# A change to a kernel

A Trainium2 kernel in raw Bass. Each change is traced through the code before it is run; then its result is given, and at the end why.

## The inputs

From the reference program:

~~~python
kernel_name = 'mk_flamingo_gated_d4_seqx_r8_5a9088'
~~~

The reference program's inputs, by name, type and shape:

~~~text
x: float32 [4, 512, 128]
ctx_1024: float32 [4, 77, 128]
mask_Bx1x1xS2_bk0: bool [4, 1, 1, 77]
mask_BxSxS2_bf0: bool [4, 512, 77]
g_xattn: float32 [4]
g_ffn: float32 [4]
L0_xattn_Wq: float32 [128, 128]
L0_xattn_bq: float32 [128]
L0_xattn_Wk: float32 [128, 128]
L0_xattn_bk: float32 [128]
L0_xattn_Wv: float32 [128, 128]
L0_xattn_bv: float32 [128]
L0_xattn_Wo: float32 [128, 128]
L0_xattn_bo: float32 [128]
L0_ffn_w1s: float32 [128, 512]
L0_ffn_w2s: float32 [128, 512]
L0_ffn_w3s: float32 [512, 128]
L0_ffn_W1: float32 [8, 128, 512]
L0_ffn_W2: float32 [8, 128, 512]
L0_ffn_W3: float32 [8, 512, 128]
L0_ffn_Wg: float32 [128, 8]
L1_xattn_Wq: float32 [128, 128]
L1_xattn_Wk: float32 [128, 128]
L1_xattn_Wv: float32 [128, 128]
L1_xattn_Wo: float32 [128, 128]
L1_xattn_rel_bias: float32 [16, 32]
L1_ffn_router_DE: float32 [128, 8]
L1_ffn_w1_eDF: float32 [8, 128, 352]
L1_ffn_w3_eDF: float32 [8, 128, 352]
L1_ffn_w2_eFD: float32 [8, 352, 128]
L1_ffn_ws1_DF: float32 [128, 352]
L1_ffn_ws3_DF: float32 [128, 352]
L1_ffn_ws2_FD: float32 [352, 128]
L2_xattn_wQ_w: float32 [1024, 128]
L2_xattn_wQ_b: float32 [1024]
L2_xattn_wK_w: float32 [1024, 128]
L2_xattn_wK_b: float32 [1024]
L2_xattn_wV_w: float32 [1024, 128]
L2_xattn_wV_b: float32 [1024]
L2_xattn_wOut_w: float32 [128, 1024]
L2_xattn_wOut_b: float32 [128]
L2_ffn_W_exp: float32 [128, 512]
L2_ffn_b_exp: float32 [512]
L2_ffn_up_weights: float32 [9, 256, 2, 2]
L2_ffn_up_bias: float32 [512]
L2_ffn_down_weights: float32 [9, 256, 2, 2]
L2_ffn_W_con: float32 [512, 128]
L2_ffn_b_con: float32 [128]
L2_ffn_down_bias: float32 [128]
L3_xattn_Wq: float32 [128, 128]
L3_xattn_Wkv: float32 [256, 128]
L3_xattn_Wout: float32 [128, 128]
L3_ffn_router_w: float32 [128, 16]
L3_ffn_gate_w: float32 [16, 128, 128]
L3_ffn_up_w: float32 [16, 128, 128]
L3_ffn_down_w: float32 [16, 128, 128]
~~~

## The kernel

This version passes the check below. Parts that the changes do not touch are left out, as marked.

~~~python
import numpy as np
import concourse.bass as bass
from concourse import mybir
from contextlib import ExitStack
P = 128
B, S, SK, D = 4, 512, 77, 128
TOKENS = B * S
TILES = TOKENS // P
QT = S // P
GROUPS = TILES // 4
BK = B * SK
HG = 8
UW = HG * SK
CHUNKS = tuple(min(c, UW - P) for c in range(0, UW, P))
# ... lines 15 to 26 left out
HID = 512
# ... lines 28 to 38 left out
def shape_constants():
# ... lines 40 to 46 left out
    c["row_head"] = ((row[:, :, None] // SK == np.arange(HG)) & (row >= seen)[:, :, None]).astype(np.float32).reshape(P, NC * HG)
# ... lines 48 to 68 left out
def flamingo_kernel(nc, d, out):
# ... lines 70 to 73 left out
    with ctx:
# ... lines 75 to 84 left out
        keys = sb("keys", B * 16 * SK)
        ctxT = sb("ctxT", BK)
# ... lines 87 to 93 left out
        half_heads = sb("half_heads", HG)
        row_head = sb("row_head", NC * HG)
# ... lines 96 to 119 left out
        row_max = [sb(f"row_max{s}", HG) for s in range(4)]
        row_sum = [sb(f"row_sum{s}", HG) for s in range(4)]
        row_inv = [sb(f"row_inv{s}", HG) for s in range(4)]
        probs = [sb(f"probs{s}", UW) for s in range(2)]
# ... lines 124 to 145 left out
        r = {n: region_r[:, k * NR:(k + 1) * NR] for k, n in enumerate(
            ("logit", "a", "b", "hot1", "hot2", "tot1", "tot2", "scan1", "scan2", "prob"))}
        r_bf = [sb(f"r_bf{k}", NR, bf16) for k in range(2)]
        rc = {n: sb(f"rc_{n}", NR) for n in ("rev", "step", "carry")}
        slot_no = sb("slot_no", CHOICE_TILES[3] * 16)
        r_m = {n: sb(f"rm_{n}", 16) for n in ("m1", "m2", "m3", "nt", "cum", "base", "w1", "w2", "sum", "pf", "kp", "sr",
                                                "sr1", "sr2", "cum0", "cum1", "first0", "first1", "both0", "both1", "later")}
        pos = [sb(f"pos{k}", TILES, i32) for k in range(2)]
        expert_f = sb("expert_f", ROUTED_TILES[3])
        expert_of = sb("expert_of", ROUTED_TILES[0], i32)
        digits = sb("digits", ROUTED_TILES[3])
        up_fold = sb("up_fold", HID)
        down_fold = region_a[:, 9 * 1536 - HID:]
        zeros = y_out[0]
        psum = ctx.enter_context(nc.psum_tensor("psum", [P, 8 * BANK], f32))
        def bank(n, a=0, b=BANK, parts=P):
            return psum[0:parts, n * BANK + a:n * BANK + b]
        sorted_in = [nc.dram_tensor(f"sorted_in{c}", (CHOICE_TILES[3] * P, D), f32).ap() for c in range(2)]
        sorted_out = {l: [nc.dram_tensor(f"sorted_out{l}_{c}", (n * P, D), f32).ap() for c in range(CHOICES[l])]
                      for l, n in CHOICE_TILES.items()}
        rel_dram = nc.dram_tensor("rel_dram", (16, DELTAS), f32)
        s = {n: sem(n) for n in (
            "phase_done", "keys_in", "values_in", "queries_in", "outs_in", "buckets_in", "loaded_rest", "zeros_set", "slots_zeroed", "kv_psum", "kT_ready",
            "rel_stored", "bias_first", "bias_loaded", "reloaded", "xn_ready", "xnT_psum", "xnT_sbuf", "qT_psum",
            "qT_sbuf", "rope_step", "scores_psum", "scores_prep", "row_max_done", "scores_shifted", "probs_ready",
            "probs_inverted", "probs_scaled", "probsT_psum", "probsT_sbuf", "out_psum", "out_inverted", "out_scaled",
            "outT_psum", "outT_sbuf", "proj_psum", "x_new", "stats_done", "mask2_copied", "dve_chain", "pool_chain",
            "logits_psum", "rank_psum", "hots_ready", "pos_ready", "weights_ready", "scattered", "scattered_second", "up_psum",
            "act_ready", "hid_ready", "y_psum", "y_taken", "bfly_loaded", "stored",
            "v_taken", "repeated", "tables_loaded", "x_loaded", "experts_loaded", "rel_psum",
            "rel_evac", "v2_taken", "k2_taken", "wq_ones", "vw_taken_v", "vw_taken_a", "keys_taken_v", "keys_taken_a",  "rstd_ready", "var_ready", "mean_var_done",
            "fold_psum", "bias_masked", "bv_ready", "tanh_ready", "x_biased", "vw_first", "vw_rest", "gate_ready", "softmax_done",
            "combined", "layer_rstd", "keys_set_v", "keys_set_a", "fold_taken", "half_heads_set", "down_moved", "router_in", "nmr_ready", "xn2_ready", "rT_psum", "rT_sbuf", "gated", "experts_ready", "bias_ready")}
        xin_loaded = [sem(f"xin_loaded{k}") for k in range(2)]
        bfly_weights = [sem(f"bfly_weights{k}") for k in range(2)]
        gathered = [sem(f"gathered{g}") for g in range(GROUPS)]
        y_stored = [sem(f"y_stored{k}") for k in range(2)]
        def pairs(eng, n, body, first=1):
            n_pairs, last = (n + 1) // 2, 1 + n % 2
            for i in range(first):
                body(i)
            with eng.Fori(first, n_pairs - last) as i:
                body(i)
            for i in range(n_pairs - last, n_pairs):
                body(i)
        def exists(t, n):
            return 0 <= t < n if isinstance(t, int) else True
        ENGINES = 5
        def phase_end(eng, no):
            eng.drain().then_inc(s["phase_done"], 1)
            eng.wait_ge(s["phase_done"], ENGINES * no)
        def ends(no):
            return barriers[no] > (barriers[no - 1] if no else 0)
        ATT = {l: dict(layer=l, units=1 if l == 3 else 2) for l in range(4)}
        FFN = {0: dict(E=8, F=HID, act=ACT.Gelu), 1: dict(E=8, F=352, act=ACT.Silu),
               2: dict(E=0, F=HID, act=ACT.Gelu), 3: dict(E=16, F=128, act=ACT.Silu)}
        STREAMED = (0, 1, 3)
        phases, barriers = [], []
        for l in range(4):
            if l < 3:
                phases.append(("keys", l, 0))
            phases.append(("attention", l, 0))
            if l < 2:
                phases += [("shared", l, 0), ("routed", l, 0), ("shared", l, 1)]
            else:
                phases.append(("router", l, 0))
                phases += [("dense", l, 0)] if l == 2 else [("routed", l, 0), ("combine", l, 0)]
        for kind, l, part_ in phases:
            before = barriers[-1] if barriers else 0
            joined = kind == "attention" or (kind == "router" and l == 2) or kind == "shared" or (kind == "routed" and l < 2) or kind == "keys" or kind == "dense" \
                or (kind in ("router", "routed") and l == 3)
            barriers.append(before if joined else before + 1)
        UNIT = {0: 1, 1: 1, 3: 4}
# ... lines 219 to 225 stand in the diff
        totals, at = {k: 0 for k in s}, []
        totals |= {f"{name}{k}": 0 for name in ("xin_pairs", "y_pairs") for k in range(2)}
        for kind, l, part in phases:
            at.append(dict(totals))
            if kind == "attention":
                units = TILES * ATT[l]["units"]
                for k in ("xn_ready", "xnT_psum", "xnT_sbuf"):
                    totals[k] += TILES
                if l != 2:
                    for k in ("qT_psum", "qT_sbuf", "out_psum", "out_inverted", "out_scaled", "outT_psum", "outT_sbuf"):
                        totals[k] += TILES
                for k in ("proj_psum", "x_new"):
                    totals[k] += TILES
                for k in ("mean_var_done", "rstd_ready", "stats_done") + (("nmr_ready",) if l in STREAMED else ()) + ("xn2_ready",):
                    totals[k] += TILES
                for k in ("scores_psum", "row_max_done", "probs_ready", "probsT_psum", "probsT_sbuf"):
                    totals[k] += units
                if l < 2:
                    totals["scores_shifted"] += units
                if l in (1, 2):
                    totals["scores_prep"] += units
                if l == 1:
                    totals["bias_masked"] += TILES
                if l == 0:
                    totals["x_biased"] += TILES
                if l == 2:
                    for k in ("probs_inverted", "probs_scaled"):
                        totals[k] += units
                    totals["mask2_copied"] += TILES
                if l == 3:
                    totals["rope_step"] += 2 * TILES
            if kind == "router" and l == 2:
                totals["xnT_psum"] += GROUPS
                totals["xnT_sbuf"] += GROUPS
                totals["x_biased"] += TILES - 3
            if (kind == "shared" and part == 0) or (kind == "router" and l == 3):
                totals["rT_psum"] += 2
                totals["rT_sbuf"] += 2
                totals["logits_psum"] += 1
            if kind in ("shared", "dense"):
                groups = len(group_range(kind, part, l))
                jobs = groups * len(chunks(FFN[l]["F"]))
                for k in ("up_psum", "hid_ready") + (("act_ready",) if kind != "dense" else ()):
                    totals[k] += jobs
                for k in ("y_psum", "x_new"):
                    totals[k] += groups
            if kind == "keys" and l != 3:
                totals["mean_var_done"] += 1 if l == 0 else 2
            if kind == "dense":
                for k in ("mean_var_done", "rstd_ready"):
                    totals[k] += TILES
                totals["stats_done"] += TILES
            if kind == "routed":
                n = ROUTED_TILES[l] // UNIT[l]
                for k in ("xnT_psum", "xnT_sbuf", "weights_ready", "up_psum", "act_ready", "hid_ready", "y_psum", "y_taken"):
                    totals[k] += n
                for k in range(2):
                    totals[f"xin_pairs{k}"] += (n + 1 - k) // 2
                    totals[f"y_pairs{k}"] += (n + 1 - k) // 2
        scatters_before, n_scat = {}, 0
        for l in (0, 1, 3):
            scatters_before[l] = n_scat
            n_scat += TILES
        up_w = {0: region_a[:, 0:9 * 1024], 1: region_b[:, 0:9 * 704], 3: region_b[:, 0:16 * 256]}
        down_w = {0: region_a[:, 9 * 1024:9 * 1536], 1: region_b[:, 9 * 704:9 * 1088], 3: region_b[:, 4096:4096 + 16 * 128]}
        xnT_of = {0: region_c[:, 2880:2880 + TILES * P], 1: region_a[:, 3328:3328 + TILES * P],
                  2: region_a[:, 4096:4096 + TILES * P], 3: region_c[:, 0:TILES * P]}
        xn_of = {l: xn_all[:, :] for l in range(3)} | {3: keys[:, 2464:2464 + TILES * D]}
        LAG = {0: 4, 1: 4, 3: 4}
        hidT_of = {0: keys[:, 0:4096], 1: keys[:, 0:4096], 2: region_c[:, 0:4096]}
        up_now = {l: [(region_r if l < 3 else region_a[:, 7168:9216])[:, k * 1024:(k + 1) * 1024] for k in range(2)] for l in (0, 1, 3)}
        wide = [region_a[:, 4096 + k * 512:4096 + (k + 1) * 512] for k in range(6)]
        slots_over = region_a[:, 9216:9216 + CHOICE_TILES[3] * 16]
        ffn_in = {0: xin, 1: xin, 3: wide[0:2]}
        ffn_inT = {0: xnT, 1: xnT, 3: wide[2:4]}
        ffn_out = {0: y_out, 1: y_out, 3: wide[4:6]}
        extra = {0: region_c[:, 0:2 * UW], 1: region_a[:, 6656:6656 + 2 * UW], 2: region_c[:, 0:2 * UW]}
        P_SLOTS = {l: [probs[0][:, :], probs[1][:, :], e[:, 0:UW], e[:, UW:2 * UW]] for l, e in extra.items()}
        P_SLOTS[3] = P_SLOTS[0][0:2]
        values = {0: region_b, 1: region_a[:, 9216:13312], 3: region_a}
        vw_keys = region_a[0:SK, 0:B * 16 * D]
        vw = region_b[:, 0:B * 2 * NC * D]
        def vw_group(j):
            b, g = j // 4, j % 4
            return vw_keys.rearrange("p (b f i h e) -> p b f i h e", b=B, f=2, h=2, e=D)[:, b, g // 2, :, g % 2, :]
        repeated = region_r[:, 0:B * UW]
# ... lines 312 to 315 left out
        bias1_masked = [region_a[:, 512 + k * 2 * UW:512 + (k + 1) * 2 * UW] for k in range(2)]
        mask1_add = region_a[:, 512 + 4 * UW:512 + 4 * UW + BK]
# ... lines 318 to 333 left out
        key_loads = [
            (ctxT[:, :], d["ctxT"]), (wk[:, :], d["L0_xattn_Wk"]), (heads8[:, :], d["heads8"]),
            (cols[:, 1:2], d["L0_xattn_bk"].rearrange("(p a) -> p a", a=1))]
        value_loads = [(row_head[:, :], d["row_head"]), (wv[:, :], d["L0_xattn_Wv"])]
        query_loads = [
            (ident[:, :], d["ident"]), (wq[:, :], d["L0_xattn_Wq"]),
            (cols[:, 0:1], d["L0_xattn_bq"].rearrange("(p a) -> p a", a=1)),
            (gates_in[:, 0:4], rows("g_xattn").to_broadcast([P, 4])),
            (gates_in[:, 4:8], rows("g_ffn").to_broadcast([P, 4])),
# ... lines 343 to 347 left out
        x_loads = [(x[:, g * 512:(g + 1) * 512].rearrange("p (t e) -> p t e", e=D),
                    d["x"][g * 512:(g + 1) * 512, :].rearrange("(t p) e -> p t e", p=P)) for g in range(GROUPS)]
        rest_loads = expert_loads(0, ("L0_ffn_w1s", "L0_ffn_w2s", "L0_ffn_w3s"), ("L0_ffn_W1", "L0_ffn_W2", "L0_ffn_W3"))
        rest_loads += [
            (mask1_raw[:, :], d["mask1"].to_broadcast([P, BK])),
# ... lines 353 to 362 left out
        early_loads = {
            0: [(ctxT[:, :], d["ctxT_backwards"]), (wk[:, :], d["L1_xattn_WkT"]), (wv[:, :], d["L1_xattn_WvT"])],
            1: [(ctxT[:, :], d["ctxT"])],
# ... lines 366 to 371 left out
        late_loads = {
            0: [(wq[:, :], d["L1_xattn_WqT"]), (wo[:, :], d["L1_xattn_WoT"])],
            1: [(wkT2, d["L2_xattn_WkT"]), (wvT2, d["L2_xattn_WvT"]),
                (dense_bias[0], rows("L2_ffn_b_con").to_broadcast([P, D])), (dense_bias[1], rows("L2_ffn_down_bias").to_broadcast([P, D])),
# ... lines 376 to 383 left out
        RELOADED_1 = 16 * (len(early_loads[0]) + len(late_loads[0]))
# ... lines 385 to 391 left out
        VJ = B
# ... lines 393 to 415 left out
        def _(sp):
# ... lines 417 to 425 left out
            for no, (kind, l, sub) in enumerate(phases):
                z = at[no]
                if kind == "keys" and l == 0:
# ... lines 429 to 433 left out
                    for c in range(2):
                        sp.dma_start(sorted_in[c].rearrange("(t p) e -> p t e", p=P),
                                     zeros[:, :].rearrange("p (a e) -> p a e", a=1).to_broadcast([P, CHOICE_TILES[3], D]))\
                            .then_inc(s["slots_zeroed"], 16)
                    continue
                if kind == "attention":
                    if l == 0:
                        sp.wait_ge(s["kv_psum"], KV[1]["kv_psum"])
                    if l == 1:
                        sp.wait_ge(s["kv_psum"], KV[2]["kv_psum"])
                        sp.wait_ge(s["repeated"], 2)
# ... lines 445 to 447 left out
                    for dst, src in early_loads[l]:
                        sp.dma_start(dst, src).then_inc(s["reloaded"], 16)
                    reloads += len(early_loads[l])
                    sp.wait_ge(s["reloaded"], 16 * reloads)
# ... lines 452 to 457 left out
                if kind == "router" or (kind == "shared" and sub == 0):
# ... lines 459 to 462 left out
                    for dst, src in late_loads[l]:
                        sp.dma_start(dst, src).then_inc(s["reloaded"], 16)
# ... lines 465 to 471 left out
                if (kind == "shared" and sub == 1) or kind == "dense":
                    sp.wait_ge(s["reloaded"], 16 * reloads)
# ... lines 474 to 480 left out
                if kind == "keys" and l == 2:
                    from_keys = vw_keys.rearrange("p (b u h e) -> p b u h e", b=B, u=2, e=D)
                    to_chunks = vw.rearrange("p (b u c e) -> p b u c e", b=B, u=2, e=D)
                    for b0, b1 in ((0, 1), (1, B)):
                        sp.wait_ge(s["vw_taken_v"], 2 * b1)
                        sp.wait_ge(s["vw_taken_a"], 2 * b1)
                        for h in range(HG):
# ... lines 488 to 527 left out
                if kind == "combine":
                    for g in range(GROUPS):
# ... lines 530 to 534 left out
            sp.wait_ge(s["stored"], 16 * GROUPS)
        def scores(k):
            two = psum[:, 2 * k * BANK:(2 * k + 2) * BANK].rearrange("p (a c) -> p a c", a=2)
            return two[:, :, 0:UW // 2].rearrange("p a (h k) -> p a h k", k=SK)
        def by_head(ap):
            return ap.rearrange("p (a h k) -> p a h k", a=2, k=SK)
        def over_keys(ap):
            return ap.rearrange("p (a h o) -> p a h o", a=2, o=1).to_broadcast([P, 2, HG // 2, SK])
# ... lines 543 to 546 left out
        def _(pe):
            mm, tr = nc.tensor.matmul, nc.tensor.transpose
            def keys_phase(l, z, before):
# ... lines 550 to 555 left out
                mm(bank(K_BANK[l], 0, BK), wk[:, :], ctxT[:, :], start=True, stop=True).then_inc(s["kv_psum"], 1)
                if l == 0:
                    pe.wait_ge(s["values_in"], 16 * len(value_loads))
                pe.wait_ge(s["repeated"], REPEATED[l] + 1)
                for b in range(B):
# ... lines 561 to 564 left out
                    for c in range(NC):
                        o = 2 * BANK + (b % 2) * 2 * BANK + c * D
                        last = mm(psum[:, o:o + D], repeated[:, b * UW + CHUNKS[c]:b * UW + CHUNKS[c] + P], wv[:, :], start=True, stop=True)
# ... lines 568 to 583 left out
            def last_keys():
                for n, w in enumerate((wk, wks)):
                    mm(bank(K_BANK[3] + n, 0, BK), w[:, :], ctxT[:, :], start=True, stop=True).then_inc(s["kv_psum"], 1)
            def last_values(b):
                if b == 0:
                    pe.wait_ge(s["repeated"], REPEATED[3] + 1)
                else:
                    pe.wait_ge(s["v_taken"], V_TAKEN[3] + b)
                for c in range(NC):
                    o = 4 * BANK + c * D
                    last = mm(psum[:, o:o + D], repeated[:, b * UW + CHUNKS[c]:b * UW + CHUNKS[c] + P], wv[:, :], start=True, stop=True)
                last.then_inc(s["kv_psum"], 1)
            def keys_phase2(z, before):
                pe.wait_ge(s["reloaded"], RELOADED_2)
                for j in range(16):
# ... lines 599 to 604 left out
                    mm(bank(j % 8, 0, BK), w[:, c * P:(c + 1) * P], ctxT[:, :], start=True, stop=True).then_inc(s["kv_psum"], 1)
                for j in range(B * 4):
# ... lines 607 to 632 left out
            def first_shared_up(l, no):
# ... lines 634 to 639 left out
                shared_steps("shared", 0, l, z)[0](0, 0)
            def attention_phase(l, z, no):
# ... lines 642 to 653 left out
                def score(t, h, k, kt, first_two):
# ... lines 655 to 664 left out
                    for half in range(2):
                        o = bank(2 * k + half, 0, UW // 2)
                        at_k = b * (units * UW) + h * UW + half * (UW // 2)
                        last = mm(o, q[:, :], keys[:, at_k:at_k + UW // 2], start=True, stop=True)
                    last.then_inc(s["scores_psum"], 1)
                def scores_of_both(t):
# ... lines 671 to 673 left out
                    at_k = t // QT * UW
                    for half in range(2):
                        for h in range(2):
                            rows_h = slice(64 * h, 64 * h + 64)
                            last = mm(bank(2 * h + half, 0, UW // 2), qT[t % 2][rows_h, :],
                                      keys[rows_h, at_k + half * (UW // 2):at_k + (half + 1) * (UW // 2)], start=True, stop=True)
# ... lines 680 to 698 left out
                def attend(t, h, k, first_tile):
# ... lines 700 to 713 left out
                    for i in range(NC):
# ... lines 715 to 718 left out
                        else:
                            w = HG * (HD[l] + 1)
# ... lines 721 to 749 left out
                if l == 1:
                    pe.wait_ge(s["reloaded"], RELOADED_1)
# ... lines 752 to 756 left out
                if l == 3:
                    pe.wait_ge(s["reloaded"], RELOADED_3)
# ... lines 759 to 765 left out
                if l == 3:
# ... lines 767 to 769 left out
                    pe.wait_ge(s["v_taken"], V_TAKEN[3] + B)
                    score(0, 0, 0, 0, True)
                    score(1, 0, 1, 1, True)
                elif l == 0:
                    pe.wait_ge(s["keys_set_v"], 1)
                    pe.wait_ge(s["keys_set_a"], 1)
                    pe.wait_ge(s["v_taken"], V_TAKEN[0] + B)
# ... lines 777 to 879 left out
            def router_phase(l, z):
                if l == 3:
                    return choices_tail(z)
                pe.wait_ge(s["reloaded"], RELOADED_KEYS_3)
                last_keys()
                last_values(0)
                for g in range(GROUPS):
# ... lines 887 to 895 left out
            def ranks(h, c):
# ... lines 897 to 899 left out
                for first in range(c + 1):
                    last = mm(totals_at(h, c), ones_bf[:, :], r_bf[1][:, first * RANKS + HALF - 1:(first + 1) * RANKS:HALF],
                              start=first == 0, stop=first == c)
# ... lines 903 to 921 left out
            def shared_steps(kind, part, l, z):
# ... lines 923 to 925 left out
                groups = group_range(kind, part, l)
                def up(g, c):
# ... lines 928 to 932 left out
                    if kind == "dense":
                        pe.wait_ge(s["xnT_sbuf"], z["xnT_sbuf"] - GROUPS + g + 1)
# ... lines 935 to 940 left out
                def down(g):
# ... lines 942 to 947 left out
                    if kind == "shared" and part == 1 and n == 0:
# ... lines 949 to 958 left out
            def shared_phase(kind, part, l, z):
                groups = group_range(kind, part, l)
                if not groups:
                    return
                up, down = shared_steps(kind, part, l, z)
                if kind == "shared" and part == 0:
                    routes_tail(l, z, up)
                for g in groups:
                    for c in range(len(chunks(FFN[l]["F"]))):
                        if not (kind == "shared" and part == 0 and g == 0):
# ... lines 969 to 971 left out
                    if kind == "dense" and g < GROUPS - 1:
# ... lines 973 to 996 left out
            def routed_phase(l, z):
# ... lines 998 to 1001 left out
                def normalised(t, k, first):
                    pe.wait_ge(xin_loaded[k], 16 * (z[f"xin_pairs{k}"] + (t - k) // 2 + 1) if isinstance(t, int)
                               else 16 * (z[f"xin_pairs{k}"] + 1) + (t - k) * 8)
                    if not first:
# ... lines 1006 to 1020 left out
                def down(t, k, es, first):
                    pe.wait_ge(s["hid_ready"], z["hid_ready"] + t + 1)
                    if not first:
# ... lines 1024 to 1048 left out
            for no, (kind, l, sub) in enumerate(phases):
# ... lines 1050 to 1056 left out
                elif kind in ("shared", "dense"):
# ... lines 1058 to 1063 left out
        def _(act):
            run = nc.scalar.activation
# ... lines 1066 to 1069 left out
            def repeat_context():
                run(repeated.rearrange("p (b h k) -> p b h k", b=B, k=SK),
                    ctxT[:, :].rearrange("p (b h k) -> p b h k", b=B, h=1).to_broadcast([P, B, HG, SK]), ACT.Copy).then_inc(s["repeated"], 1)
            def value_ones(l):
                hd = HD[l]
                v = values[l][:, 0:B * ATT[l]["units"] * NC * HG * (hd + 1)].rearrange("p (b c h w) -> p b c h w", b=B, h=HG, w=hd + 1)
                for b in range(B):
                    run(v[:, b, :, :, hd].rearrange("p (u c) h -> p u c h", c=NC),
                        row_head[:, :].rearrange("p (u c h) -> p u c h", u=1, h=HG).to_broadcast([P, ATT[l]["units"], NC, HG]), ACT.Copy)
            def key_heads(l):
                act.wait_ge(s["kT_ready"], REPEATED[l] + 1)
                n, sel = {0: (HG, half_heads), 1: (16, heads8), 3: (8, heads16)}[l]
                for h in range(n):
                    last = run(keys[:, 0:B * n * SK].rearrange("p (b h k) -> p b h k", b=B, k=SK)[:, B // 2:, h, :],
                               kT[:, B // 2 * SK:].rearrange("p (b k) -> p b k", k=SK), ACT.Copy, scale=sel[:, h:h + 1])
                last.then_inc(s["keys_set_a"], 1)
            def keys_phase(l, z):
                if l == 2:
                    for j in range(8):
                        act.wait_ge(s["kv_psum"], z["kv_psum"] + 8 + j + 1)
                        run(kT2[:, j * BK:(j + 1) * BK], bank(j, 0, BK), ACT.Identity, bias=colk2[:, 8 + j:9 + j]).then_inc(s["k2_taken"], 1)
                    for j in range(1, B * 4, 2):
                        act.wait_ge(s["kv_psum"], z["kv_psum"] + 16 + j + 1)
                        run(vw_group(j), bank(j % 8, parts=SK).rearrange("p (i e) -> p i e", e=D), ACT.Copy).then_inc(s["vw_taken_a"], 1)
                    for h in range(1, 16, 2):
                        act.wait_ge(s["kv_psum"], z["kv_psum"] + 32 + h + 1)
                        run(keys[:, :].rearrange("p (b h k) -> p b h k", b=B, k=SK)[:, :, h, :],
                            bank(h % 8, 0, BK).rearrange("p (b k) -> p b k", k=SK), ACT.Copy, scale=0.125).then_inc(s["keys_taken_a"], 1)
# ... lines 1098 to 1100 left out
                if l == 0:
                    repeat_context()
# ... lines 1103 to 1107 left out
                if l == 1:
                    act.wait_ge(s["fold_psum"], 1)
                    run(down_fold[:, :], bank(7), ACT.Copy).then_inc(s["fold_taken"], 1)
                if l == 0:
                    act.wait_ge(s["layer_rstd"], LAYER_RSTD[0] + 1)
                    for t in range(2):
                        run(xin[t][:, :], x[:, t * D:(t + 1) * D], ACT.Identity, scale=rstd[:, t:t + 1], bias=minus_mean[:, t:t + 1])\
# ... lines 1115 to 1117 left out
                    run(tanh_g[:, :], gates_in[:, :], ACT.Tanh).then_inc(s["tanh_ready"], 1)
                    run(rel_by_delta[:, 0:BANK], bank(6, 0, BANK, parts=16), ACT.Copy).then_inc(s["rel_evac"], 1)
                    run(rel_by_delta[:, BANK:DELTAS], bank(7, 0, DELTAS - BANK, parts=16), ACT.Copy).then_inc(s["rel_evac"], 1)
            def attention_phase(l, z):
                units = ATT[l]["units"]
                def normalised(t, k):
                    act.wait_ge(s["xnT_psum"], z["xnT_psum"] + t + 1)
                    run(xnT[k][:, :], bank(MIX, 0, D), ACT.Copy).then_inc(s["xnT_sbuf"], 1)
                def queries(t, k):
# ... lines 1127 to 1129 left out
                    if l == 0:
                        run(qT[k][:, :], bank(MIX, D, 2 * D), ACT.Identity, bias=cols[:, 0:1]).then_inc(s["qT_sbuf"], 1)
                    else:
                        run(qT[k][:, :], bank(MIX, D, 2 * D), ACT.Copy).then_inc(s["qT_sbuf"], 1)
                def exps(t, h, k):
                    if l < 2:
                        act.wait_ge(s["scores_shifted"], z["scores_shifted"] + t * units + h + 1)
                        run(P_SLOTS[l][k], P_SLOTS[l][k], ACT.Exp).then_inc(s["probs_ready"], 1)
# ... lines 1138 to 1141 left out
                    for i in range(HG):
                        sums = {"accum_out": row_sum[k][:, i:i + 1]} if l == 2 else {}
                        last = run(P_SLOTS[l][k][:, i * SK:(i + 1) * SK], bank(2 * (k % 2) + i // 4, (i % 4) * SK, (i % 4 + 1) * SK), ACT.Exp,
                                   bias=row_max[k][:, i:i + 1], **sums)
                    last.then_inc(s["probs_ready"], 1)
                def probs_copy(t, h, k):
                    act.wait_ge(s["probsT_psum"], z["probsT_psum"] + t * units + h + 1)
                    last = run(probsT[k][:, :], psum[:, TRANSPOSED:TRANSPOSED + TW], ACT.Copy)
                    if l in STREAMED and h == 0 and t >= LAG[l]:
                        u2 = t - LAG[l]
                        last = run(xnT_of[l][:, u2 * P:(u2 + 1) * P], psum[:, TRANSPOSED + TW:TRANSPOSED + TW + P], ACT.Copy)
                    last.then_inc(s["probsT_sbuf"], 1)
                def out_copy(t):
                    act.wait_ge(s["outT_psum"], z["outT_psum"] + t + 1)
                    run(outT[:, :], bank(MIX, 3 * D, 4 * D) if l == 3 else bank(MIX, 2 * D, 3 * D), ACT.Copy).then_inc(s["outT_sbuf"], 1)
                def layer_norm(t, k):
# ... lines 1158 to 1161 left out
                    run(xin[k][:, :], x[:, t * D:(t + 1) * D], ACT.Identity, scale=rstd[:, t:t + 1], bias=minus_mean[:, t:t + 1])\
# ... lines 1163 to 1218 left out
                                layer_norm(t + 3, 1 - k)
                            if l in STREAMED and exists(t - 3, TILES):
                                second_norm(l, t - 3, z)
                            if exists(t + 1, TILES):
                                exps(t + 1, 1, 3 - 2 * k)
                for i in range(TILES // 2):
                    body(i)
                if l == 3:
                    out_copy(TILES - 2)
                if l in STREAMED:
                    second_norm(l, TILES - 3, z)
                    if l < 2:
                        second_norm(l, TILES - 2, z)
                if l != 2:
                    out_copy(TILES - 1)
            def second_norm(l, t, z):
                if l == 0 and t == 0:
                    act.wait_ge(s["rel_stored"], 16)
                act.wait_ge(s["nmr_ready"], z["nmr_ready"] + t + 1)
                run(xn_of[l][:, t * D:(t + 1) * D], x[:, t * D:(t + 1) * D], ACT.Identity, scale=rstd[:, t:t + 1], bias=minus_mean[:, t:t + 1])\
                    .then_inc(s["xn2_ready"], 1)
            def gate(l):
                act.wait_ge(s["hots_ready"], HOTS[l] + 1)
                run(r_m["kp"][:, :], r_m["m3"][:, :], ACT.Sigmoid).then_inc(s["gate_ready"], 1)
            def gate_rows(t):
                if t == 0:
                    act.wait_ge(s["gate_ready"], 1)
                rows_t = xn_all[:, t * D:(t + 1) * D]
                run(rows_t, rows_t, ACT.Copy, scale=r_m["kp"][:, t:t + 1]).then_inc(s["gated"], 1)
            def router_phase(l, z, attention_z):
                if l == 3:
                    for a, b in ((TILES - 4, TILES - 2), (TILES - 2, TILES)):
                        done = a > TILES - 4
                        if done:
                            second_norm(l, TILES - 2, attention_z)
                            second_norm(l, TILES - 1, attention_z)
                        act.wait_ge(s["rT_psum"], z["rT_psum"] + done + 1)
                        run(xnT_of[3][:, a * P:b * P], bank(5, P, (1 + b - a) * P), ACT.Copy).then_inc(s["rT_sbuf"], 1)
                    act.wait_ge(s["softmax_done"], 1)
                    run(r["prob"], r["prob"], ACT.Exp).then_inc(s["softmax_done"], 1)
                    return
                repeat_context()
                for g in range(GROUPS):
                    act.wait_ge(s["xnT_psum"], z["xnT_psum"] + g + 1)
                    run(xnT_of[l][:, g * 512:(g + 1) * 512], bank(7 - g % 2), ACT.Copy).then_inc(s["xnT_sbuf"], 1)
            def shared_phase(kind, part, l, z, no):
                cs = chunks(FFN[l]["F"])
                C = len(cs)
                groups = group_range(kind, part, l)
                tail = kind == "shared" and part == 0
                if kind == "shared" and part == 1 and l == 0:
                    act.wait_ge(s["down_moved"], 1)
                for g in groups:
                    for c, (c0, cn) in enumerate(cs):
                        n = g - groups[0]
                        j = n * C + c
                        h = ((n % 2) * C + c) * 512
                        if tail and l == 1 and 3 <= j < 7:
                            if j == 3:
                                gate(l)
                            for t in range(4 * (j - 3), 4 * (j - 2)):
                                gate_rows(t)
                        act.wait_ge(s["up_psum"], z["up_psum"] + j + 1)
                        run(hidT_of[l][0:cn, h:h + 512], bank(j % 2, parts=cn), FFN[l]["act"])\
                            .then_inc(s["hid_ready" if kind == "dense" else "act_ready"], 1)
                        if kind == "dense" and j == 1:
                            value_ones(3)
                        if kind == "dense" and j == 7:
                            key_heads(3)
                        if tail and j == 0:
                            act.wait_ge(s["rT_psum"], z["rT_psum"] + 1)
                            run(xnT_of[l][:, (TILES - 4) * P:(TILES - 1) * P], bank(5, P, 4 * P), ACT.Copy).then_inc(s["rT_sbuf"], 1)
                        if tail and j == 1:
# ... lines 1292 to 1302 stand in the diff
                x_T, y = ffn_inT[l], ffn_out[l]
                def normalised(t, k):
                    act.wait_ge(s["xnT_psum"], z["xnT_psum"] + t + 1)
                    run(x_T[k][:, :], bank(7, 0, U * D), ACT.Copy).then_inc(s["xnT_sbuf"], 1)
                def activate(t, k):
                    act.wait_ge(s["up_psum"], z["up_psum"] + t + 1)
                    for parts, a, b in hidden_parts(l):
                        last = run(hid[k][0:parts, a:b], bank(k, a, b, parts=parts), FFN[l]["act"])
                    last.then_inc(s["act_ready"], 1)
                def take_y(t, k, first_two):
                    act.wait_ge(s["y_psum"], z["y_psum"] + t + 1)
                    if not first_two:
                        act.wait_ge(y_stored[k], 16 * (z[f"y_pairs{k}"] + (t - k) // 2) if isinstance(t, int) else 16 * z[f"y_pairs{k}"] + (t - k) * 8)
                    run(y[k][:, :], bank(6, 0, U * D), ACT.Copy).then_inc(s["y_taken"], 1)
                normalised(0, 0)
                normalised(1, 1)
                activate(0, 0)
                def body(i):
                    for k in range(2):
                        t = 2 * i + k
                        if not exists(t, n):
                            continue
                        if exists(t + 2, n):
                            normalised(t + 2, k)
                        if exists(t + 1, n):
                            activate(t + 1, 1 - k)
                        take_y(t, k, isinstance(t, int) and t < 2)
                pairs(act, n, body)
            for no, (kind, l, sub) in enumerate(phases):
                z = at[no]
                if kind == "keys":
                    keys_phase(l, KV[l])
                elif kind == "attention":
                    attention_phase(l, z)
                elif kind == "router":
                    router_phase(l, z, at[no - 1])
                elif kind in ("shared", "dense"):
                    shared_phase(kind, sub, l, z, no)
                elif kind == "routed":
                    routed_phase(l, z)
                if ends(no):
                    phase_end(act, barriers[no])
        @block.vector
        def _(dve):
            tt, copy = nc.vector.tensor_tensor, nc.vector.tensor_copy
            links = [0]
            def link(instruction):
                links[0] += 1
                instruction.then_inc(s["dve_chain"], 1)
                dve.wait_ge(s["dve_chain"], links[0])
            nc.vector.memset(zeros[:, :], 0.0)
            nc.vector.memset(ones_bf[:, :], 1.0)
            nc.vector.memset(ones_row[:, :], 1.0)
            nc.vector.memset(ones16[:, :], 1.0)
            nc.vector.memset(minus_half[:, :], -0.5)
            nc.vector.memset(masked2[:, :], MASKED_L2).then_inc(s["zeros_set"], 1)
            def x_tile(t):
                return x[:, ds(t * D, D)]
            def normalise(t, out_tile, first=0, end=D):
                return nc.vector.tensor_scalar(out_tile, x[:, t * D + first:t * D + end],
                                               mean_var[:, ds(2 * t, 1)], rstd[:, ds(t, 1)], ALU.subtract, ALU.mult)
            def step_over(place):
                nc.vector.memset(stepped[:, place:place + 1], 0.0)
            def tile_stats(t, k, n, streamed_n=0):
                if not (isinstance(n, int) and n < 2):
                    dve.wait_ge(s["rstd_ready"], n - 1)
                if streamed_n >= 2:
                    dve.wait_ge(s["nmr_ready"], streamed_n - 1)
                step_over(2 * k)
                nc.vector.bn_stats(tile_bn[k][:, :], x_tile(t)).then_inc(s["stats_done"], 1)
                dve.wait_ge(s["stats_done"], n + 1)
                step_over(2 * k + 1)
                nc.vector.bn_aggr(tile_mv[k][:, :], tile_bn[k][:, :]).then_inc(s["mean_var_done"], 1)
# ... lines 1376 to 1391 left out
            def add_routed(l, g, before):
                dve.wait_ge(gathered[g], 64 * (l + 1))
                if g == GROUPS - 1:
# ... lines 1395 to 1402 left out
                if g >= GROUPS - 2:
                    last.then_inc(s["mean_var_done"], 1)
            def key_blocks(l, b):
                n, sel = {0: (HG, half_heads), 1: (16, heads8), 3: (8, heads16)}[l]
                return tt(keys[:, b * n * SK:(b + 1) * n * SK].rearrange("p (h k) -> p h k", k=SK),
                          kT[:, b * SK:(b + 1) * SK].rearrange("p (h k) -> p h k", h=1).to_broadcast([P, n, SK]),
                          sel[:, :].rearrange("p (h k) -> p h k", k=1).to_broadcast([P, n, SK]), ALU.mult)
            def take_values(l, b, counted, o):
                units, hd = ATT[l]["units"], HD[l]
                w = hd + 1
                v = values[l][:, 0:B * units * NC * HG * w].rearrange("p (b u c h w) -> p b u c h w", b=B, u=units, c=NC, w=w)
                dve.wait_ge(s["kv_psum"], counted + b + 1)
                from_v = psum[:, o:o + NC * D].rearrange("p (c u h w) -> p u c h w", c=NC, u=units, w=hd)
                for u in range(units):
                    last = tt(v[:, b, u, :, :, 0:hd], from_v[:, u], row_head[:, :].rearrange("p (c h w) -> p c h w", c=NC, w=1)
                              .to_broadcast([P, NC, HG, hd]), ALU.mult)
# ... lines 1419 to 1421 left out
            def last_keys():
# ... lines 1423 to 1426 left out
                for table, n, o in ((rope_cos, 0, k3), (rope_sin, 1, rot)):
                    c = table[:, 0:SK].rearrange("p (b k) -> p b k", b=1).to_broadcast([P, B, SK])
# ... lines 1429 to 1435 left out
            def keys_phase(l, z, before):
                if l == 2:
# ... lines 1438 to 1446 left out
                    link(tt(wq3[:, :, 0:D - 1], wq3[:, :, 0:D - 1], wq3[:, :, D - 1:D].to_broadcast([P, 8, D - 1]), ALU.subtract))
                    copy(wq3[:, :, D - 1:D], colk2[:, 0:8].rearrange("p (c e) -> p c e", e=1)).then_inc(s["wq_ones"], 1)
                    for j in range(0, B * 4, 2):
# ... lines 1450 to 1453 left out
                    for h in range(0, 16, 2):
# ... lines 1455 to 1458 left out
                        nc.vector.tensor_scalar(keys[:, :].rearrange("p (b h k) -> p b h k", b=B, k=SK)[:, :, h, :],
# ... lines 1460 to 1465 left out
                if l == 0:
                    dve.wait_ge(s["keys_in"], 16 * len(key_loads))
                    tt(half_heads[:, :], heads8[:, 0:HG], heads8[:, HG:2 * HG], ALU.add).then_inc(s["half_heads_set"], 1)
                    dve.wait_ge(s["half_heads_set"], 1)
                    dve.wait_ge(s["outs_in"], 16 * len(out_loads))
                    copy(qT[0][:, :], cols[:, 2:3].to_broadcast([P, D])).then_inc(s["bv_ready"], 1)
# ... lines 1472 to 1481 left out
                for b in range(B):
# ... lines 1483 to 1493 left out
            def attention_phase(l, z):
# ... lines 1495 to 1502 left out
                def shift(t, h, p, first_ones):
# ... lines 1504 to 1508 left out
                    if l == 2:
                        if h == 0:
                            dve.wait_ge(s["mask2_copied"], z["mask2_copied"] + t + 1)
                        m = mask2_tile[p // 2][:, :].rearrange("p (a h k) -> p a h k", a=1, h=1).to_broadcast([P, 2, HG // 2, SK])
                        c = masked2[:, :].rearrange("p (a h k) -> p a h k", a=1, h=1).to_broadcast([P, 2, HG // 2, SK])
# ... lines 1514 to 1522 left out
                    if l == 1:
                        if h == 0:
                            dve.wait_ge(s["bias_masked"], z["bias_masked"] + t + 1)
                        tt(src, src, by_head(bias1_masked[t % 2][:, h * UW:(h + 1) * UW]), ALU.add)\
# ... lines 1527 to 1552 left out
                def scale_out(t, k):
# ... lines 1554 to 1556 left out
                    o = bank(OUT, 0, units * HG * w).rearrange("p (h w) -> p h w", w=w)
                    dve.wait_ge(s["out_psum"], z["out_psum"] + t + 1)
                    inv = out_inv[k][:, 0:units * HG].rearrange("p (h o) -> p h o", o=1)
# ... lines 1560 to 1563 left out
                    tt(out_n[k][:, :].rearrange("p (h w) -> p h w", w=w - 1), o[:, :, 0:w - 1],
                       inv.to_broadcast([P, units * HG, w - 1]), ALU.mult).then_inc(s["out_scaled"], 1)
# ... lines 1566 to 1693 left out
            def over_16(ap):
                return ap.rearrange("p (t e) -> p t e", e=1).to_broadcast([P, HALF, 16])
            def over_half(ap):
                return ap.rearrange("p (e t) -> p e t", t=1).to_broadcast([P, 16, HALF])
            def hot_of(h, c):
                return half_of(r[f"hot{c + 1}"], h)
            def choice_tops(h, c, t0, t1):
# ... lines 1701 to 1704 left out
                def over_n(ap):
                    return ap.rearrange("p (t e) -> p t e", e=1).to_broadcast([P, n, 16])
# ... lines 1707 to 1722 left out
            def choice_ranks(h, c):
                dve.wait_ge(s["rank_psum"], HOTS[3] + 2 * h + c + 1)
                tt(r[f"scan{c + 1}"][:, 0:RANKS], ranks_at(h, c), hot_of(h, c), ALU.mult)
                link(copy(r_m[f"both{h}" if c else f"first{h}"][:, :], totals_at(h, c)))
# ... lines 1727 to 1729 left out
            def choice_bases(h):
                over = r["b"].rearrange("p (e t) -> p e t", t=TILES)
                both = r_m[f"both{h}"][:, :].rearrange("p (e t) -> p e t", t=1).to_broadcast([P, 16, TILES])
# ... lines 1733 to 1736 left out
            def choice_places(h, c):
                a, off, pf = r["a"][:, 0:RANKS], r_m["sr"][:, :], r_m["pf"][:, 0:HALF]
                if c:
                    link(nc.vector.scalar_tensor_tensor(off, r_m["base"][:, :], float(P), r_m[f"first{h}"][:, :], ALU.mult, ALU.add))
# ... lines 1741 to 1746 left out
            def choice_experts(h):
# ... lines 1748 to 1750 left out
                link(tt(over, r_m[f"cum{h}"][:, :].rearrange("p (n e) -> p n e", n=1).to_broadcast([P, n, 16]),
# ... lines 1752 to 1776 left out
            def routes(l, z, gate_hid):
# ... lines 1778 to 1785 left out
                def over_experts(ap):
                    return ap.rearrange("p (t e) -> p t e", e=1).to_broadcast([P, TILES, E])
                def over_tiles(ap):
                    return ap.rearrange("p (e t) -> p e t", t=1).to_broadcast([P, E, TILES])
# ... lines 1790 to 1811 left out
                link(tt(over, r_m["cum"][:, 0:E].rearrange("p (n e) -> p n e", n=1).to_broadcast([P, n, E]),
# ... lines 1813 to 1816 left out
            def shared_phase(kind, part, l, z):
                cs = chunks(FFN[l]["F"])
                C = len(cs)
                groups = group_range(kind, part, l)
                def new_x(g):
# ... lines 1822 to 1824 left out
                    if kind == "dense":
                        dve.wait_ge(s["x_biased"], TILES + (4 * (g + 1) if g < GROUPS - 1 else TILES - 3))
# ... lines 1827 to 1840 left out
                tail = kind == "shared" and part == 0
# ... lines 1842 to 1884 left out
            def combine_phase(l):
                choice_weights()
                for g in range(GROUPS):
                    cols_g = slice(g * 512, (g + 1) * 512)
                    dve.wait_ge(gathered[g], 64 * 4)
                    for buf, w in ((xn_all, "w1"), (keys, "w2")):
                        y3 = buf[:, cols_g].rearrange("p (t e) -> p t e", e=D)
                        link(tt(y3, y3, r_m[w][:, 4 * g:4 * g + 4].rearrange("p (t e) -> p t e", e=1).to_broadcast([P, 4, D]), ALU.mult))
# ... lines 1893 to 1896 left out
            for no, (kind, l, sub) in enumerate(phases):
# ... lines 1898 to 1906 left out
                elif kind in ("shared", "dense"):
# ... lines 1908 to 1915 left out
        def _(pool):
# ... lines 1917 to 1927 left out
            def butterfly(src, dst_last, other, temps, weights, w_sb, rows_, stages, transposed):
                bufs = [src, other]
                def load_weights(n):
                    pool.dma_start(w_sb[n % 2], weights[stages[n], :, :, :].rearrange("(a k) i j -> a (k i j)", a=1)
                                   .to_broadcast([P, 4 * (HID // 2)])).then_inc(bfly_weights[n % 2], 16)
                load_weights(0)
                for n, stage in enumerate(stages):
# ... lines 1935 to 1943 left out
                    def weight(a, b):
                        c = 2 * b + a if transposed else 2 * a + b
                        w = w_sb[n % 2].rearrange("p (r n s c) -> p r n s c", r=1, s=st, c=4)[:, :, :, :, c]
                        return w.to_broadcast([P, rows_, nb, st]) if rows_ > 1 else w
# ... lines 1948 to 1953 left out
            def up_butterfly():
                first, second, first_row = (region_b[:, 2880 + k * HID:2880 + (k + 1) * HID] for k in range(3))
# ... lines 1956 to 1958 left out
                sources = ((first, d["L2_ffn_W_exp"]), (first_row, d["L2_ffn_W_exp"][0:1, :].to_broadcast([P, HID])),
                           (b_exp, rows("L2_ffn_b_exp")), (up_bias, rows("L2_ffn_up_bias")))
                def load_weights(n):
                    pool.dma_start(w_sb[n % 2], d["L2_ffn_up_weights"][n:n + 1, :, :, :].rearrange("a k i j -> a (k i j)")
                                   .to_broadcast([P, 4 * (HID // 2)])).then_inc(bfly_weights[n % 2], 16)
# ... lines 1964 to 1967 left out
                def half_stage(n, a):
                    st = 2 ** n
                    nb = HID // (2 * st)
                    i, o = (first, second)[n % 2], up_fold[:, :] if n == STAGES - 1 else (second, first)[n % 2]
                    if a == 0:
                        if n + 1 < STAGES:
                            load_weights(n + 1)
                        if n == 0:
                            pool.wait_ge(s["bfly_loaded"], 16 * loads[0])
                            link(tt(first, first, first_row, ALU.subtract))
                            link(nc.gpsimd.tensor_copy(first[0:1, :], b_exp))
# ... lines 1979 to 2016 left out
            for no, (kind, l, sub) in enumerate(phases):
# ... lines 2018 to 2056 left out
                elif kind == "attention" and l == 1:
                    for t in range(TILES):
# ... lines 2059 to 2065 left out
                        tt(bias1_masked[t % 2].rearrange("p (h k) -> p h k", k=SK),
                           bias1[:, q * 2 * UW:(q + 1) * 2 * UW].rearrange("p (h k) -> p h k", k=SK),
                           mask1_add[:, b * SK:(b + 1) * SK].rearrange("p (h k) -> p h k", h=1).to_broadcast([P, 2 * HG, SK]), ALU.add)\
# ... lines 2069 to 2073 left out
                elif kind == "attention" and l == 2:
# ... lines 2075 to 2078 left out
                    def scale_probs(t, h, p):
                        pool.wait_ge(s["probs_inverted"], z["probs_inverted"] + 2 * t + h + 1)
                        p3 = P_SLOTS[2][p].rearrange("p (h k) -> p h k", k=SK)
                        tt(p3, p3, row_inv[p][:, :].rearrange("p (h k) -> p h k", k=1).to_broadcast([P, HG, SK]), ALU.mult)\
                            .then_inc(s["probs_scaled"], 1)
                    def bias_to_x(a, b):
                        pool.wait_ge(s["xn2_ready"], z["xn2_ready"] + b)
                        tiles = x[:, a * D:b * D].rearrange("p (t e) -> p t e", e=D)
                        tt(tiles, tiles, bias_x[:, :].rearrange("p (t e) -> p t e", t=1).to_broadcast([P, b - a, D]), ALU.add)\
# ... lines 2088 to 2109 left out
                elif kind == "shared" and sub == 0:
# ... lines 2111 to 2137 left out
                elif kind == "shared" and sub == 1:
# ... lines 2139 to 2144 left out
def kernel(**inputs):
# ... lines 2146 to 2156 left out
    g["ctxT"] = T(a["ctx_1024"].reshape(BK, D))
# ... lines 2158 to 2169 left out
    g["mask1"] = _np.ascontiguousarray(a["mask_Bx1x1xS2_bk0"].reshape(B, SK)[:, ::-1]).reshape(1, BK)
# ... lines 2171 to 2181 left out
    return r.results[0]["out_x"].reshape(B, S, D)
~~~

## The check

Each version is built for the chip and then run in the instruction-level simulator with its race detector on. The run must end, and the outputs must be finite and agree with the reference within bounds. A version can fail by a data race, a semaphore race, a deadlock, NaN or inf, wrong values, a read of memory that it has not written, or a refusal by the build. The simulator fills memory that was never written with NaN and refuses most reads of bytes that still belong to an earlier tile.

## Change 1, to the kernel above

~~~diff
--- before.py
+++ after.py
@@ -219,7 +219,7 @@
         def group_range(kind, part, l):
             if kind == "dense":
                 return range(GROUPS)
-            first = GROUPS if l == 1 else GROUPS - 1
+            first = GROUPS if l < 2 else GROUPS - 1
             return range(0, first) if part == 0 else range(first, GROUPS)
         def chunks(F):
             return [(c, min(P, F - c)) for c in range(0, F, P)]
@@ -1292,11 +1292,9 @@
                             second_norm(l, TILES - 1, at[no - 1])
                             act.wait_ge(s["rT_psum"], z["rT_psum"] + 2)
                             run(xnT_of[l][:, (TILES - 1) * P:TILES * P], bank(5, P, 2 * P), ACT.Copy).then_inc(s["rT_sbuf"], 1)
-                        if kind == "shared" and part == 1 and l == 0:
-                            last = run(repeated[:, c * UW:(c + 1) * UW].rearrange("p (h k) -> p h k", k=SK),
-                                       ctxT[:, c * SK:(c + 1) * SK].rearrange("p (h k) -> p h k", h=1).to_broadcast([P, HG, SK]), ACT.Copy)
-                            if c == B - 1:
-                                last.then_inc(s["repeated"], 1)
+                if kind == "shared" and part == 1 and l == 0:
+                    act.wait_ge(s["reloaded"], RELOADED_1)
+                    repeat_context()
             def routed_phase(l, z):
                 F, U = FFN[l]["F"], UNIT[l]
                 n = ROUTED_TILES[l] // U
~~~

### Trace

1. Diff, in order.
   - Hunk 1: `first = GROUPS if l < 2 else GROUPS - 1`. Layer 0's part 0 becomes `range(0, 4)` and part 1 `range(4, 4)`. This touches jobs, hidT slots in `keys`, and the totals of `up_psum`, `act_ready`, `hid_ready`, `y_psum` and `x_new`.
   - Hunk 2: removes the four chunk copies into `repeated` inside the ACT loop. It adds a wait on `reloaded` at `RELOADED_1` and one `repeat_context()` after the loop, which touches `region_r`, `ctxT` and `repeated`.

2. Totals. FFN[0] has F=512, so C=4. Part 0 goes from 12 jobs to 16, and part 1 from 4 to 0. `groups = len(group_range(...))` feeds `totals`, so each phase's `z` moves with the range. Both parts still sum to 16 jobs and 4 groups, so later phases keep their bases. Routed waits take the larger base from `at`.

3. hidT slots: does group 3 overrun or collide? `h = ((n % 2) * C + c) * 512`. Job 0 gives h=0. Job 8 (n=2, c=0) gives h=0 again. Job 15 (n=3, c=3) gives 7*512=3584, ending at 4096, inside `keys[:, 0:4096]` of 4928. The wrap at n=2 already existed; n=3 reuses the n=1 slots. The PE order of `up` and `down` is partly omitted, but it is governed by the same group loop. Width closes here.

4. Input of group 3: is `xnT_of[0]` complete before `up(3, 0)`? Group 3 needs columns 1536 to 2047, tiles 12 to 15. ACT copies tiles 12 to 14 at j=0 and tile 15 at j=1, each incrementing `rT_sbuf`. Group 3 first appears at j=12. PE calls `routes_tail(l, z, up)` before the remaining groups; its body is omitted. Layer 1 has the same four-group tail with 3 chunks per group. No circular wait appears: ACT's j=1 copy depends on `rT_psum`, not on group 3.

5. Could updating x for group 3 now precede its normalisation? ACT's `second_norm` on tile 15 reads `x` before the second transpose is copied. The `y` of group 3 needs its `up`, which needs that transposed tile, so DVE's new x follows the read. That dependency closes the question.

6. Empty part 1 on each engine. PE has `if not groups: return`, leaving no matmul. ACT still executes `act.wait_ge(s["down_moved"], 1)`, skips its loop, and reaches the new lines. DVE and Pool bodies for part 1 are partly omitted; layer 1 already passes through an empty part 1, but layer-specific lines cannot be checked.

7. New `reloaded` wait. `early_loads[0]` has 3 entries and `late_loads[0]` 2, so the threshold is 16*5=80. SP issues the late loads in shared sub 0, and in sub 1 it waits for `16 * reloads`. The value is reachable without ACT part 1. Does another DMA fill the count early? 80 is the sum of all five at full value, and `early_loads[1]` belongs to a later attention phase guarded by `repeated` 2. The Trainium skill's DMA page says only the full increment means data landed; here the full sum is required.

8. `repeat_context()` writes `repeated`, 4*616=2464 columns. For b=0, h=0, k=0 it writes column 0; for b=3, h=7, k=76 column 2463, the same bytes as the four removed copies. It increments `repeated` once, as `c == B - 1` did. Operand shapes match: [P, 4, 8, 77]. ACT already runs this function in layer 0 keys.

9. Removed ordering: the old copies followed `up_psum` waits of part 1. `up_now[0]` is `region_r[:, 0:2048]`, overlapped by `repeated`. Before part 1, ACT's last `take_y` waits for the final routed `y_psum`. The tensor page says matmuls complete in program order, so all routed readers of `up_now` are finished by then. `down_moved` remains ahead of the copy too.

10. PE's next K matmul comes before `pe.wait_ge(s["repeated"], REPEATED[l] + 1)`. Could it read an old `ctxT` or `wk`? SP waits for the early loads, which contain both, during an earlier phase. Lines 550 to 555 and SP's routed stores are omitted, so the chain into PE is not fully visible. The value matmuls do wait for `repeated`, which now itself follows all five loads.

11. The branch `if kind == "shared" and part == 1 and n == 0` on PE goes dead. What it waited for is omitted. ACT's bank 6 reads precede its `repeated` increment, which covers the value matmuls but not the earlier K matmul.

12. Forecast: the counts, slots and addresses agree. The riskiest new access is the early overwrite of `region_r`, closed by the final `y_psum` wait together with `down_moved`. The remaining risk is a data race from the vanished part 1 waits, or a stall in an omitted part 1 body. No printed line establishes either, so a pass is the likelier result.

Verdict before the run: it passes the check (chance of passing: 69 in 100).

### Result

The version passed the check.

## Why change 1 passed

A near version deadlocked:

~~~text
DeadlockException: Deadlock detected!
simulate(): machine quiescent with 76 timeline(s) still parked — deadlock:
  core 0 I-10415: parked on SemWait { wait: SyncWait { sync_type: semaphore, id: 171, ant_name: Some("mean_var_done"), wait_mode: sem_ge_imm, wait_value: Some(18), wait_reg: None }, receive_overhead_ns: 35 }
  core 0 I-1779: parked on SemWait { wait: SyncWait { sync_type: semaphore, id: 156, ant_name: Some("repeated"), wait_mode: sem_ge_imm, wait_value: Some(2), wait_reg: None }, receive_overhead_ns: 29 }
[cut]
~~~

From that version to this one:

~~~diff
--- before.py
+++ after.py
@@ -1293,9 +1293,7 @@
                             act.wait_ge(s["rT_psum"], z["rT_psum"] + 2)
                             run(xnT_of[l][:, (TILES - 1) * P:TILES * P], bank(5, P, 2 * P), ACT.Copy).then_inc(s["rT_sbuf"], 1)
-                        if kind == "shared" and part == 1 and l == 0:
-                            last = run(repeated[:, c * UW:(c + 1) * UW].rearrange("p (h k) -> p h k", k=SK),
-                                       ctxT[:, c * SK:(c + 1) * SK].rearrange("p (h k) -> p h k", h=1).to_broadcast([P, HG, SK]), ACT.Copy)
-                            if c == B - 1:
-                                last.then_inc(s["repeated"], 1)
+                if kind == "shared" and part == 1 and l == 0:
+                    act.wait_ge(s["reloaded"], RELOADED_1)
+                    repeat_context()
             def routed_phase(l, z):
                 F, U = FFN[l]["F"], UNIT[l]
~~~

The easiest break is the second `repeated` increment. With `first = GROUPS if l < 2 else GROUPS - 1`, layer 0's part 1 becomes `range(4, 4)`, so ACT's `for g in groups:` runs no trip. The near version still kept the copies, and `last.then_inc(s["repeated"], 1)` under `if c == B - 1:`, inside that loop. The increment was therefore never issued.

Its message shows I-1779 parked on `repeated` with wait value 2. The message names no engine; PE's `pe.wait_ge(s["repeated"], REPEATED[l] + 1)` fits. The `mean_var_done` wait for 18 is likely downstream.

The passing version puts the work after the loop, at the loop's own indentation, so ACT reaches it although `groups` is empty. `repeat_context()` writes the same 4 * 616 = 2464 columns and ends with one `.then_inc(s["repeated"], 1)`, so the count still reaches 2.

The printed lines also support the ordering, although the routed matmuls themselves are left out. `act.wait_ge(s["reloaded"], RELOADED_1)` waits for 16 * (3 + 2) = 80, which includes the `ctxT` load. ACT's last `take_y` wait on `y_psum` follows the routed matmuls that read `up_now[0]`, which overlaps `repeated`. The rule, from the code and the message: an increment inside a loop with no trips never happens, and its waiters park.

The trace in hindsight. Step 8 decided it: `repeat_context()` covers the same 2464 columns and increments `repeated` once. Together with step 6's empty loop, the near version's deadlock confirms the need for that increment; it does not test the columns.

The near-version consequence, that copies left in the loop would lose the increment, was only implicit in steps 6 and 8.

Steps 4, 6, 10 and 11 leaned on left-out lines: `routes_tail`, DVE's and Pool's part 1, the K matmul's start, and PE's dead branch. The pass shows that the simulator found no stall and no race there. Which unseen waits provide that order stays unknown, and a chip run is not run.

To carry over. When a range becomes empty, list every semaphore increment and copy inside loops over it, and check that each one a later wait counts on is still issued outside the loop, with waits for its inputs.
